# A change to a kernel

A Trainium2 kernel in raw Bass. Each change is traced through the code before it is run; then its result is given, and at the end why.

## The kernel

This version passes the check below. Parts that the changes do not touch are left out, as marked.

~~~python
from contextlib import ExitStack
import numpy as np
import concourse.bass as bass
from concourse import mybir
ALU = mybir.AluOpType
ACT = mybir.ActivationFunctionType
AX_X = mybir.AxisListType.X
F32 = mybir.dt.float32
F16 = mybir.dt.float16
BF16 = mybir.dt.bfloat16
I32 = mybir.dt.int32
P = 128
# ... lines 13 to 17 left out
def build_program(nc, t):
    B, S, D = t["x"].shape
    H = t["w1a"].shape[1]
# ... lines 21 to 23 left out
    KD = D // P
    KH = H // P
    TB = S // P
    PAIRS = B * TB // 2
    NW = float(H * D)
    assert TB == 4 and KD == 2 and KH == 8 and S == 512 and A == 64 and B % 2 == 0
    with ExitStack() as ctx:
        def sb(name, shape, dt=F32):
            return ctx.enter_context(nc.sbuf_tensor(name, shape, dt))
        def sem(name):
            return ctx.enter_context(nc.semaphore(name))
        def sems(name, n):
            return [sem(f"{name}{k}") for k in range(n)]
        def wait(eng, s, n):
            if isinstance(n, int) and n <= 0:
                return
            eng.wait_ge(s, n)
        psum = ctx.enter_context(nc.psum_tensor("banks", [P, 8, 512], F32))
        def bank(k, n=1):
            return psum[:, k, :] if n == 1 else psum[:, k:k + n, :]
        def bank16(k, dt):
            return psum[:, k, :].bitcast(dt)
        id32 = sb("id32", [P, P])
        id16 = sb("id16", [P, P], F16)
        idb = sb("idb", [P, P], BF16)
        ones = sb("ones", [P, P])
        nhalf = sb("nhalf", [P, 2])
        ids_sb = sb("ids_sb", [1, 2 * B], I32)
# ... lines 52 to 64 left out
        taps = sb("taps", [P, KH, 3])
        convb = sb("convb", [P, KH])
# ... lines 67 to 70 left out
        xtok = sb("xtok", [P, TB, D])
        xT = sb("xT", [P, KD, S])
# ... lines 73 to 84 left out
        z = [sb(f"z{k}", [P, 2, D]) for k in range(2)]
        amz = sb("amz", [P, 2, 2])[:, :, 0]
        sz = sb("sz", [P, 2, 2])[:, :, 0]
        qsz = [sb(f"qsz{k}", [P, 2]) for k in range(2)]
        dqz = [sb(f"dqz{k}", [P, 2]) for k in range(2)]
        rz = sb("rz", [P, 2, D])
        qshi = sb("qshi", [P, 2], BF16)
        qsr1 = sb("qsr1", [P, 2])
        qsmid = sb("qsmid", [P, 2], BF16)
        qsr2 = sb("qsr2", [P, 2])
        qc = sb("qc", [P, 2, 3, 3], BF16)
        qT = [sb(f"qT{k}", [P, 2, KD, P], BF16) for k in range(2)]
        qcT = [sb(f"qcT{k}", [P, 2, P], BF16) for k in range(2)]
        g1 = [sb(f"g1_{k}", [P, H]) for k in range(2)]
        am1 = [sb(f"am1_{k}", [P, 1]) for k in range(2)]
        s1 = [sb(f"s1_{k}", [P, 1]) for k in range(2)]
        qs1 = [sb(f"qs1_{k}", [P, 1]) for k in range(2)]
        dq1 = [[sb(f"dq1_{r}_{k}", [P, 1]) for k in range(2)] for r in range(2)]
        r1 = [sb(f"r1_{k}", [P, H]) for k in range(2)]
# ... lines 104 to 114 stand in the diff
        s_raw = sems("s_raw", 4)
        s_wsum = sem("s_wsum")
        s_wtot = sem("s_wtot")
        s_wsc = sem("s_wsc")
        s_low = sem("s_low")
        s_tern = sems("s_tern", 4)
        s_b1 = sem("s_b1")
        s_b1dram = sem("s_b1dram")
        s_b9 = sem("s_b9")
        s_b9z = sem("s_b9z")
        s_ids = sem("s_ids")
        s_ldT = sem("s_ldT")
        s_ldx = sem("s_ldx")
        s_ldw2 = sem("s_ldw2")
        s_ldgb = sem("s_ldgb")
        s_hmm = sem("s_hmm")
        s_relu = sem("s_relu")
        s_admm = sem("s_admm")
        s_xx = sem("s_xx")
# ... lines 134 to 161 left out
        scratch = nc.dram_tensor("x_after_layer0", (B, P, TB, D), F32, kind="Internal").ap()
        b1_scratch = nc.dram_tensor("b1_parts", (3, P, KH), BF16, kind="Internal").ap()
        xb_flat = xb[:, :, :, :].rearrange("p n a d -> p (n a d)")
# ... lines 165 to 182 left out
        g2, r2, q2T = g1, r1, q1T
# ... lines 184 to 218 left out
        p_am2 = sem("p_am2")
        p_s2 = sem("p_s2")
        p_qs2 = sems("p_qs2", TB)
        p_r2 = sems("p_r2", TB)
        p_t2 = sems("p_t2", TB)
        p_q2T = sems("p_q2T", TB)
        p_dn = sems("p_dn", TB)
        p_o = sems("p_o", TB)
        p_st = sems("p_st", 2)
        def in_slot(i, sp, lag, n):
            k = sp - lag
            if isinstance(i, int) and not 0 <= 2 * i + k < n:
                return None
            return 2 * i + k, k % 2, i + (k - k % 2) // 2
        def item(ap, n):
            return ap[bass.ds(n, 1)].squeeze(0)
        def pair(n):
            return n, n % 2, n // 2
        def on(op, b, *k):
# ... lines 238 to 252 stand in the diff
        x_tiles = t["x"].rearrange("b (t p) d -> b p t d", p=P)
        xT_tiles = t["xT"].rearrange("(k p) (b s) -> b p k s", p=P, b=B)
        cw1_all = t["cw1"].rearrange("l (k p) a -> l p k a", p=P)
        out_tiles = t["out"].rearrange("b (t p) d -> b t p d", p=P)
        wl_all = t["cwl1"].rearrange("l (k p) o -> l p k o", p=P)
        block = ctx.enter_context(nc.Block())
        @block.sync
# ... lines 260 to 265 stand in the diff
            def load_adapter_in(b):
# ... lines 267 to 273 stand in the diff
                lang = language(b)
                wait(sp, s_admm, s)
                sp.dma_start(cw2[0:A, :], item(t["cw2"], lang)).then_inc(s_ldw2, 16)
# ... lines 277 to 283 stand in the diff
            def slot(i, sp_):
                if not isinstance(i, int) or 0 <= i < B - 1:
                    if sp_ == 0:
                        load_adapter_in(i + 1)
                    else:
                        load_tokens(i + 1, 2 * i + 2)
                if (c := in_slot(i, sp_, 3, PAIRS)):
                    n, par, h = c
                    sp.wait_ge(s_x1[1], n + 1)
                    sp.dma_start(item(scratch, h)[:, 2 * par:2 * par + 2, :], x1[par][:, :, :]) \
                        .then_inc(s_st1[par], 16)
            def load2(b):
                par = b % 2
                sp.wait_ge(s_st1[0], 16 * (b + 1))
                sp.wait_ge(s_st1[1], 16 * (b + 1))
                wait(sp, p_xT[1], b - 1)
                sp.dma_start(x2[par][:, :, :], scratch[b]).then_inc(p_ldx[par], 16)
                subj = sp.value_load(ids_sb[0:1, bass.ds(b + B, 1)], min_val=0, max_val=NS - 1)
                wait(sp, p_lin[1], b - 1)
                sp.dma_start(wl1[par][:, :, :], item(wl_all, subj)).then_inc(p_ldw[par], 16)
# ... lines 304 to 313 left out
            def slot2(s):
# ... lines 315 to 326 left out
            slot(0, 0)
            slot(0, 1)
            slot(1, 0)
            slot(1, 1)
            for i in range(2, B - 1):
                slot(i, 0)
                slot(i, 1)
            slot(B - 1, 0)
            slot(B - 1, 1)
            load2(0)
            slot(B, 0)
            slot(B, 1)
            slot(B + 1, 0)
            for s in range(B + 3):
                slot2(s)
            sp.wait_ge(p_st[0], 32 * B)
            sp.wait_ge(p_st[1], 32 * B)
        @block.scalar
        def _(act):
            names = ["w1a", "w2a", "w1b", "w2b"]
            def load_weights(n):
                act.dma_start(raw[n].rearrange("p (k h) -> p k h", k=[KD, KH][n % 2]),
                              t[names[n]].rearrange("(k p) h -> p k h", p=P)).then_inc(s_raw[n], 16)
            def weight_sum(n):
                act.wait_ge(s_raw[n], 16)
# ... lines 352 to 369 stand in the diff
                    n, par, h = a2
                    act.wait_ge(s_qsz, n + 1)
                    wait(act, s_zT, n)
                    for k in range(2):
                        ins = act.activation(rz[:, k, :], z[par][:, k, :], ACT.Copy, scale=qsz[par][:, k:k + 1],
                                             bias=ROUND)
                    ins.then_inc(s_rz, 1)
                def untranspose_z():
                    n, par, h = a2
                    act.wait_ge(s_zT, n + 1)
                    if isinstance(n, int) and n < 2:
                        act.wait_ge(s_b9z, 3)
                    wait(act, s_up[1], n - 1)
                    act.activation(qT[par][:, :, :, :].rearrange("p a k c -> p (a k c)"),
                                   bank16(BANK_QT, F16)[:, 0:512], ACT.Copy, bias=-OFFSET)
                    act.activation(qcT[par][0:9, :, :].rearrange("p a c -> p (a c)"),
                                   bank16(BANK_QT, BF16)[0:9, 512:768], ACT.Copy).then_inc(s_qT, 1)
                second = isinstance(i, int) and (i, sp) == (1, 0)
                coming = a1 if second else in_slot(i, sp, -1, PAIRS) if sp == 1 else None
                if isinstance(i, int) and (i, sp) == (0, 1):
# ... lines 390 to 415 left out
            def adapter_hidden(a1):
                n, par, h = a1
                act.wait_ge(s_hmm, h + 1)
                act.wait_ge(s_ldT, 48 * (h + 1))
                wait(act, s_admm, n)
                act.activation(hT[0:A, :], bank(BANK_AD)[0:A, :], ACT.Relu, bias=cb1[:, 0:1]).then_inc(s_relu, 1)
            def gelu(b_, k):
# ... lines 423 to 426 left out
                act.activation(g1[k][:, :], bank(BANK_UP + 2 * k, 2), ACT.Gelu,
# ... lines 428 to 431 left out
                wait(act, s_dn[k], n)
                act.activation(q1T[k][:, :, :].rearrange("p k c -> p (k c)"),
                               bank16(BANK_T1, F16)[:, :], ACT.Copy, bias=-OFFSET).then_inc(s_q1T[k], 1)
            def lead(b, k):
                act.wait_ge(p_xT[k], b + 1)
                wait(act, p_lin[k], b)
                act.activation(x2T[:, 2 * k:2 * k + 2, :, :].rearrange("p a k c -> p (a k c)"),
                               bank(BANK_X), ACT.Copy).then_inc(p_xTe[k], 1)
            def lead_q(b):
                act.wait_ge(p_yT, b + 1)
                wait(act, p_up, KH * (b - 1))
                act.activation(yT[b % 2][:, :, :], bank16(BANK_Y, F16).rearrange("p (k s) -> p k s", k=KD),
                               ACT.Copy, bias=-OFFSET).then_inc(p_yTe, 1)
            def lead_scales(b):
                act.wait_ge(p_bc, b + 1)
                wait(act, p_a, KH * (b - 1))
                act.activation(dqb[b % 2][:, :], bank(BANK_X), ACT.Copy).then_inc(p_bce, 1)
            def last_tap(b, f):
# ... lines 450 to 455 stand in the diff
                act.wait_ge(p_cT[k], b + 1)
                wait(act, p_r2[(k + 2) % TB], b + 1 if k >= 2 else b)
                act.activation(g2[k % 2][:, :], bank(BANK_C, 2), ACT.Silu).then_inc(p_silu[k], 1)
            def round2(b, k):
                act.wait_ge(p_qs2[k], b + 1)
                wait(act, p_t2[(k + 2) % TB], b + 1 if k >= 2 else b)
                act.activation(r2[k % 2][:, :], g2[k % 2][:, :], ACT.Copy, scale=qs2[k % 2][:, 0:1],
                               bias=ROUND).then_inc(p_r2[k], 1)
            def untranspose2(b, k):
                act.wait_ge(p_t2[k], b + 1)
                wait(act, p_dn[(k + 2) % TB], b + 1 if k >= 2 else b)
                act.activation(q2T[k % 2][:, :, :].rearrange("p k c -> p (k c)"),
                               bank16(BANK_T2, F16)[:, :], ACT.Copy, bias=-OFFSET).then_inc(p_q2T[k], 1)
            def seam():
                slot(B, 0)
                gelu(pair(PAIRS - 1), 0)
                lead(0, 0)
                untranspose(pair(PAIRS - 2), 0)
                gelu(pair(PAIRS - 1), 1)
                lead(0, 1)
                untranspose(pair(PAIRS - 2), 1)
                untranspose(pair(PAIRS - 1), 0)
                untranspose(pair(PAIRS - 1), 1)
            def slot2(s):
                on(lead_scales, s - 1)
                on(round2, s - 3, 0)
                on(last_tap, s - 2, 6)
                on(silu, s - 3, 2)
                on(last_tap, s - 2, 7)
                on(lead_q, s - 1)
                on(lead, s, 0)
                on(untranspose2, s - 3, 0)
                on(last_tap, s - 1, 0)
                on(last_tap, s - 1, 1)
                on(silu, s - 3, 3)
                on(untranspose2, s - 3, 1)
                on(lead, s, 1)
                on(round2, s - 3, 2)
                on(last_tap, s - 1, 2)
                on(last_tap, s - 1, 3)
                on(silu, s - 2, 0)
                on(untranspose2, s - 3, 2)
                on(last_tap, s - 1, 4)
# ... lines 499 to 512 stand in the diff
                if isinstance(n, int) and n <= 0:
                    return
                pool.wait_ge(s, n)
                if not isinstance(n, int):
                    pool.nop(nofuse=True)
            pool.memset(ones[:, :], 1.0).then_inc(s_ones, 1)
            pool.memset(nhalf[:, :], -0.5).then_inc(s_ident, 1)
# ... lines 520 to 526 stand in the diff
                def split_scales():
                    n, par, h = a2
                    wait(pool, s_zT, n)
                    pwait(s_qsz, n + 1)
                    q = qsz[par]
                    pool.tensor_copy(qshi[:, :], q[:, :]).then_inc(s_split[0], 1)
                    pool.wait_ge(s_split[0], n + 1)
                    pool.tensor_tensor(qsr1[:, :], q[:, :], qshi[:, :], ALU.subtract).then_inc(s_split[1], 1)
                    pool.tensor_copy(qc[:, :, 0, :], qshi[:, :].unsqueeze(2).to_broadcast([P, 2, 3]))
                    pwait(s_split[1], n + 1)
                    pool.tensor_copy(qsmid[:, :], qsr1[:, :]).then_inc(s_split[2], 1)
                    pool.wait_ge(s_split[2], n + 1)
                    pool.tensor_tensor(qsr2[:, :], qsr1[:, :], qsmid[:, :], ALU.subtract).then_inc(s_split[3], 1)
                    pool.tensor_copy(qc[:, :, 1, :], qsmid[:, :].unsqueeze(2).to_broadcast([P, 2, 3]))
                    pwait(s_split[3], n + 1)
                    pool.tensor_copy(qc[:, :, 2, :], qsr2[:, :].unsqueeze(2).to_broadcast([P, 2, 3])) \
                        .then_inc(s_qc, 1)
                def scale_of_up():
                    n, par, h = a2
                    if isinstance(i, int) and (i, sp) == (0, 1):
                        pool.wait_ge(s_wsc, 1)
# ... lines 548 to 557 left out
                def residual():
                    n, par, h = a1
                    pwait(s_ldx, 16 * (h + 1))
                    pool.tensor_tensor(xb[:, bass.ds(n, 1), :, :].squeeze(1), xtok[:, 2 * par:2 * par + 2, :],
# ... lines 562 to 574 left out
            def round1(b_, k):
                n, par, h = b_
                wait(pool, s_t1[k], n)
                pwait(s_qs1[k], n + 1)
                pool.tensor_scalar(r1[k][:, :], g1[k][:, :], qs1[k][:, 0:1], ROUND, ALU.mult, ALU.add) \
                    .then_inc(s_r1[k], 1)
                pwait(s_x1[k], n - 1)
                pool.tensor_scalar(dq1[par][k][:, :], s1[k][:, :], ws[:, 1:2], 0.0, ALU.mult, ALU.add) \
                    .then_inc(s_dq1[k], 1)
            def round_y(b, k):
                wait(pool, p_yT, b)
                pool.wait_ge(p_qsy, b + 1)
                for j in (2 * k, 2 * k + 1):
                    ins = pool.tensor_scalar(ry[:, j, :], y[:, j, :], qsy[:, j:j + 1], ROUND, ALU.mult, ALU.add)
                ins.then_inc(p_ry[k], 1)
            def spread_of_up(b):
                wait(pool, p_bc, b)
                pool.wait_ge(p_sy, b + 1)
                pool.tensor_scalar(dqy[:, :], sy, ws[:, 2:3], 0.0, ALU.mult, ALU.add).then_inc(p_dqy, 1)
            def scale_of_down(b, k):
                wait(pool, p_o[k], b)
                pool.wait_ge(p_s2, TB * b + k + 1)
# ... lines 597 to 602 stand in the diff
            def tap_sum(b, q):
                c = conv[b % 2]
                pool.wait_ge(p_first, KH * b + 2 * q + 2)
                pool.wait_ge(p_mid, KH * b + 2 * q + 2)
                pool.tensor_tensor(c[:, 2 * q:2 * q + 2, :], c[:, 2 * q:2 * q + 2, :],
                                   mid[q % 2][:, :, :], ALU.add).then_inc(p_sum, 1)
            def round2(b, k):
                wait(pool, p_t2[(k + 2) % TB], b + 1 if k >= 2 else b)
                pool.wait_ge(p_qs2[k], b + 1)
                pool.tensor_scalar(r2[k % 2][:, :], g2[k % 2][:, :], qs2[k % 2][:, 0:1], ROUND,
                                   ALU.mult, ALU.add).then_inc(p_r2[k], 1)
            def seam():
                slot(B, 0)
                slot(B, 1)
                slot2(0)
            def slot2(s):
                on(middle_tap, s - 1, 3)
                on(round2, s - 3, 3)
                on(scale_of_down, s - 3, 3)
                on(tap_sum, s - 1, 1)
                on(spread_of_up, s)
                on(middle_tap, s - 1, 4)
                on(round_y, s, 1)
                on(round_y, s, 0)
                on(middle_tap, s - 1, 5)
                on(tap_sum, s - 1, 2)
                on(middle_tap, s - 1, 6)
                on(middle_tap, s - 1, 7)
                on(round2, s - 2, 1)
                on(scale_of_down, s - 2, 0)
                on(tap_sum, s - 1, 3)
                on(middle_tap, s, 0)
                on(scale_of_down, s - 2, 1)
                on(middle_tap, s, 1)
                on(scale_of_down, s - 2, 2)
                on(tap_sum, s, 0)
                on(middle_tap, s, 2)
            run(slot, seam, slot2, pool)
        @block.vector
# ... lines 642 to 661 stand in the diff
                    n[0] += 1
# ... lines 663 to 669 stand in the diff
                done(dve.tensor_copy(hi, full))
                done(dve.tensor_tensor(rest, full, hi, ALU.subtract))
                done(dve.tensor_copy(mid, rest))
                done(dve.tensor_tensor(rest2, rest, mid, ALU.subtract))
                dve.tensor_copy(low, rest2).then_inc(s_b1, 1)
            def slot(i, sp):
                a1, a2, b_, c_ = (in_slot(i, sp, lag, PAIRS) for lag in range(4))
                def add_adapted():
                    n, par, h = a1
                    dve.wait_ge(s_admm, n + 1)
                    dve.wait_ge(s_ldx, 16 * (h + 1))
                    dve.tensor_tensor(xx[:, :, :], xtok[:, 2 * par:2 * par + 2, :],
                                      bank(BANK_AD).rearrange("p (a d) -> p a d", a=2), ALU.add).then_inc(s_xx, 1)
                def statistics():
                    n, par, h = a1
                    dve.wait_ge(s_xx, n + 1)
                    dve.bn_stats(stats[:, 0, :], xx[:, 0, :])
                    dve.bn_stats(stats[:, 1, :], xx[:, 1, :]).then_inc(s_stats, 1)
                def mean_variance():
# ... lines 689 to 726 left out
                if isinstance(i, int) and (i, sp) == (1, 0):
                    if b_:
                        absmax1(b_, 0)
                    if a1:
                        ternary(1)
# ... lines 732 to 802 left out
            def final1(c_, k):
# ... lines 804 to 808 left out
                dve.scalar_tensor_tensor(out=x1[par][:, k, :], in0=bank(BANK_DN)[:, k * D:(k + 1) * D],
                                         scalar=dq1[par][k][:, 0:1], in1=xb[:, bass.ds(n, 1), k, :].squeeze(1),
# ... lines 811 to 815 left out
            def linear(b, k):
# ... lines 817 to 820 left out
                dve.tensor_tensor(y[:, 2 * k:2 * k + 2, :], bank(BANK_Y).rearrange("p (a d) -> p a d", a=2),
                                  bl1[par][:, :].unsqueeze(1).to_broadcast([P, 2, D]), ALU.add) \
                    .then_inc(p_y[k], 1)
            def absmax_y(b):
                dve.wait_ge(p_y[1], b + 1)
                dve.tensor_reduce(amy, y[:, :, :], AX_X, ALU.max, apply_absolute_value=True) \
                    .then_inc(p_amy, 1)
            def scale_y(b):
                wait(dve, p_dqy, b)
                dve.wait_ge(p_amy, b + 1)
                dve.tensor_scalar(sy, amy, QEPS, 1.0 / QMAX, ALU.max, ALU.mult).then_inc(p_sy, 1)
            def inverse_y(b):
                dve.wait_ge(p_sy, b + 1)
                wait(dve, p_ry[0], b)
                wait(dve, p_ry[1], b)
                dve.reciprocal(qsy[:, :], sy).then_inc(p_qsy, 1)
            def dequant(b, f):
                dve.wait_ge(p_up, KH * b + f + 1)
                dve.wait_ge(p_bce, b + 1)
                wait(dve, p_mid, KH * (b - 1) + f + 1)
# ... lines 841 to 846 stand in the diff
                dve.scalar_tensor_tensor(out=conv[b % 2][:, f, :], in0=apad[:, f, 0:S],
                                         scalar=taps[:, f, 0:1], in1=bank(BANK_U + f % 2),
                                         op0=ALU.mult, op1=ALU.add).then_inc(p_first, 1)
            def absmax2(b, k):
                dve.wait_ge(p_silu[k], b + 1)
                dve.tensor_reduce(am2[k % 2][:, :], g2[k % 2][:, :], AX_X, ALU.max, apply_absolute_value=True) \
                    .then_inc(p_am2, 1)
            def scale2(b, k):
                n = TB * b + k + 1
                dve.wait_ge(p_am2, n)
                wait(dve, p_dq2, n - 2)
                dve.tensor_scalar(s2[k % 2][:, :], am2[k % 2][:, :], QEPS, 1.0 / QMAX, ALU.max, ALU.mult) \
                    .then_inc(p_s2, 1)
            def inverse2(b, k):
                dve.wait_ge(p_s2, TB * b + k + 1)
                wait(dve, p_r2[(k + 2) % TB], b + 1 if k >= 2 else b)
                dve.reciprocal(qs2[k % 2][:, :], s2[k % 2][:, :]).then_inc(p_qs2[k], 1)
            def final2(b, k):
# ... lines 865 to 868 left out
                dve.scalar_tensor_tensor(out=o2[k % 2][:, :], in0=bank(BANK_D2)[:, (k % 2) * D:(k % 2 + 1) * D],
                                         scalar=dq2[k][:, 0:1], in1=xr[b % 2][:, k, :],
                                         op0=ALU.mult, op1=ALU.add).then_inc(p_o[k], 1)
            def seam():
                slot(B, 0)
                absmax1(pair(PAIRS - 1), 0)
                scale1(pair(PAIRS - 1), 0)
                inverse1(pair(PAIRS - 1), 0)
                linear(0, 0)
                final1(pair(PAIRS - 2), 0)
                absmax1(pair(PAIRS - 1), 1)
                scale1(pair(PAIRS - 1), 1)
                inverse1(pair(PAIRS - 1), 1)
# ... lines 882 to 885 left out
                final1(pair(PAIRS - 2), 1)
                ternary(2)
                pads()
                final1(pair(PAIRS - 1), 0)
                final1(pair(PAIRS - 1), 1)
# ... lines 891 to 893 left out
            def slot2(s):
# ... lines 895 to 906 left out
                if s == 1:
                    ternary(3)
# ... lines 909 to 912 left out
                on(dequant, s - 1, 5)
                on(inverse_y, s)
                on(absmax2, s - 2, 0)
                on(first_tap, s - 1, 4)
                on(scale2, s - 2, 0)
                on(inverse2, s - 2, 0)
                on(first_tap, s - 1, 5)
                on(final2, s - 3, 2)
                on(dequant, s - 1, 6)
                on(absmax2, s - 2, 1)
                on(dequant, s - 1, 7)
                on(scale2, s - 2, 1)
                on(inverse2, s - 2, 1)
                on(first_tap, s - 1, 6)
                on(first_tap, s - 1, 7)
                on(absmax2, s - 2, 2)
                on(dequant, s, 0)
                on(dequant, s, 1)
# ... lines 931 to 954 stand in the diff
                n, par, h = a1
                pe.wait_ge(s_ldT, 48 * (h + 1))
                wait(pe, s_xx, n)
                for k in range(KD):
                    ins = pe.matmul(bank(BANK_AD)[0:A, :], cw1[:, k, :], xT[:, k, :],
                                    start=(k == 0), stop=(k == KD - 1))
                ins.then_inc(s_hmm, 1)
            def adapter_out(a1):
                n, par, h = a1
                pe.wait_ge(s_relu, h + 1)
                pe.wait_ge(s_ldw2, 32 * (h + 1))
                wait(pe, s_xx, n)
                for k in range(2):
                    c = (2 * par + k) * P
                    ins = pe.matmul(bank(BANK_AD)[:, k * D:(k + 1) * D], hT[:, c:c + P], cw2[:, :],
                                    start=True, stop=True)
                ins.then_inc(s_admm, 1)
            def transpose_z(a2):
                n, par, h = a2
# ... lines 974 to 979 stand in the diff
                        pe.transpose(bank16(BANK_QT, F16)[:, (k * KD + c) * P:(k * KD + c + 1) * P],
                                     r16[:, k, 2 * c * P:2 * (c + 1) * P:2], id16[:, :])
                for k in range(2):
                    ins = pe.transpose(bank16(BANK_QT, BF16)[0:9, 512 + k * P:512 + (k + 1) * P],
                                       qc[:, k, :, :].rearrange("p i j -> p (i j)"), idb[:, :])
                ins.then_inc(s_zT, 1)
            def up1(b_, k):
                n, par, h = b_
                q, c = qT[par], qcT[par]
                if isinstance(n, int) and (n, k) == (0, 0):
                    pe.wait_ge(s_tern[0], 1)
                    pe.wait_ge(s_b9, 48)
                pe.wait_ge(s_qT, n + 1)
                wait(pe, s_gelu[k], n)
                for m in range(2):
                    o = bank(BANK_UP + 2 * k + m)
                    for j in range(KD):
                        pe.matmul(o, q[:, k, j, :], w_up0[:, j, m * 512:(m + 1) * 512], start=(j == 0), stop=False)
                    ins = pe.matmul(o, c[:, k, :], bias9b[:, m * 512:(m + 1) * 512], start=False, stop=True)
                ins.then_inc(s_up[k], 1)
            def transpose1(c_, k):
# ... lines 1001 to 1007 stand in the diff
                for c in range(KH):
                    ins = pe.transpose(bank16(BANK_T1, F16)[:, c * P:(c + 1) * P],
                                       r16[:, 2 * c * P:2 * (c + 1) * P:2], id16[:, :])
                ins.then_inc(s_t1[k], 1)
            def down1(c_, k):
                n, par, h = c_
                pe.wait_ge(s_q1T[k], n + 1)
                wait(pe, s_x1[1 - k], n if k == 0 else n + 1)
                for c in range(KH):
                    ins = pe.matmul(bank(BANK_DN)[:, k * D:(k + 1) * D], q1T[k][:, c, :], w_dn0[:, c, :],
                                    start=(c == 0), stop=(c == KH - 1))
                ins.then_inc(s_dn[k], 1)
            def slot(i, sp):
                a1, a2, b_, c_ = (in_slot(i, sp, lag, PAIRS) for lag in range(4))
                second = isinstance(i, int) and (i, sp) == (1, 0)
                coming = a1 if second else in_slot(i, sp, -1, PAIRS) if sp == 1 else None
                if isinstance(i, int) and (i, sp) == (0, 1):
                    coming = None
                if second:
# ... lines 1027 to 1032 stand in the diff
                        adapter_out(a1)
                    if a2:
                        transpose_z(a2)
                    return
                if b_:
                    up1(b_, 0)
                if c_:
                    transpose1(c_, 0)
                if a1:
                    adapter_out(a1)
                if b_:
                    up1(b_, 1)
                if c_:
                    transpose1(c_, 1)
                if a2:
                    transpose_z(a2)
                if c_:
                    down1(c_, 0)
                if coming:
                    adapter_in(coming)
                if c_:
                    down1(c_, 1)
            def transpose_x(b, k):
                par = b % 2
                pe.wait_ge(p_ldx[par], 16 * (b // 2 + 1))
# ... lines 1058 to 1063 stand in the diff
                for a in range(2):
                    for j in range(KD):
                        c = (a * KD + j) * P
                        ins = pe.transpose(bank(BANK_X)[:, c:c + P], x2[par][:, 2 * k + a, j * P:(j + 1) * P],
                                           id32[:, :])
                ins.then_inc(p_xT[k], 1)
            def linear(b, k):
                par = b % 2
                pe.wait_ge(p_xTe[k], b + 1)
                pe.wait_ge(p_ldw[par], 32 * (b // 2 + 1))
                if k == 0:
                    if b == 0:
                        pe.wait_ge(s_qT, PAIRS)
                    wait(pe, p_yTe, b)
                else:
                    pe.wait_ge(p_y[0], b + 1)
                for a in range(2):
                    for j in range(KD):
                        ins = pe.matmul(bank(BANK_Y)[:, a * D:(a + 1) * D], x2T[:, 2 * k + a, j, :],
# ... lines 1083 to 1095 left out
            def spread_scales(b):
                pe.wait_ge(p_dqy, b + 1)
                pe.wait_ge(p_xTe[1], b + 1)
                for k in range(TB):
                    ins = pe.transpose(bank(BANK_X)[:, k * P:(k + 1) * P],
                                       dqy[:, k:k + 1].to_broadcast([P, P]), id32[:, :])
                ins.then_inc(p_bc, 1)
            def up(b, f):
                if b == 0 and f == 0:
                    pe.wait_ge(s_gelu[0], PAIRS)
                    pe.wait_ge(s_gelu[1], PAIRS)
# ... lines 1107 to 1109 left out
                for k in range(KD):
                    ins = pe.matmul(bank(BANK_U + f % 2), w_up1[:, k, f * P:(f + 1) * P],
                                    yT[b % 2][:, k, :], start=(k == 0), stop=(k == KD - 1))
                ins.then_inc(p_up, 1)
            def transpose_conv(b, k):
# ... lines 1115 to 1119 left out
                for f in range(KH):
                    ins = pe.transpose(bank(BANK_C + f // KT)[:, (f % KT) * P:(f % KT + 1) * P],
                                       conv[b % 2][:, f, k * P:(k + 1) * P], id32[:, :])
# ... lines 1123 to 1134 left out
            def down2(b, k):
                if b == 0 and k == 0:
                    pe.wait_ge(s_x1[1], PAIRS)
# ... lines 1138 to 1143 left out
                for f in range(KH):
                    ins = pe.matmul(bank(BANK_D2)[:, (k % 2) * D:(k % 2 + 1) * D], q2T[k % 2][:, f, :],
                                    w_dn1[:, f, :], start=(f == 0), stop=(f == KH - 1))
                ins.then_inc(p_dn[k], 1)
            def seam():
                slot(B, 0)
                up1(pair(PAIRS - 1), 0)
                transpose_x(0, 0)
                transpose1(pair(PAIRS - 2), 0)
                up1(pair(PAIRS - 1), 1)
                linear(0, 0)
                transpose_x(0, 1)
                transpose1(pair(PAIRS - 2), 1)
                down1(pair(PAIRS - 2), 0)
                linear(0, 1)
                down1(pair(PAIRS - 2), 1)
                transpose1(pair(PAIRS - 1), 0)
                spread_scales(0)
                transpose1(pair(PAIRS - 1), 1)
                transpose_y(0)
                down1(pair(PAIRS - 1), 0)
                down1(pair(PAIRS - 1), 1)
            def slot2(s):
# ... lines 1167 to 1170 left out
                on(up, s - 1, 1)
                on(linear, s, 0)
                on(transpose2, s - 3, 1)
                on(transpose_x, s, 1)
                on(down2, s - 3, 0)
                on(up, s - 1, 2)
                on(up, s - 1, 3)
                on(linear, s, 1)
                on(transpose_conv, s - 2, 0)
                on(transpose2, s - 3, 2)
                on(down2, s - 3, 1)
                on(up, s - 1, 4)
                on(up, s - 1, 5)
                on(transpose_conv, s - 2, 1)
                on(transpose2, s - 3, 3)
                on(down2, s - 3, 2)
                on(spread_scales, s)
                on(up, s - 1, 6)
                on(transpose_conv, s - 2, 2)
# ... lines 1190 to 1206 stand in the diff
    import concourse.bacc as bacc
    from concourse.bass_utils import run_bass_kernel_spmd
    def lay(a):
        return np.ascontiguousarray(a)
    x = np.asarray(x)
    B, S, D = x.shape
    arrays = {
        "x": lay(x),
        "xT": lay(x.reshape(B * S, D).T),
        "ids0": lay(np.asarray(itok_B_0_8).reshape(1, B)),
        "ids1": lay(np.asarray(itok_B_0_7).reshape(1, B)),
        "cw1": lay(L0_cond_W1),
        "cb1": lay(np.asarray(L0_cond_b1)[:, :, None]),
        "cw2": lay(L0_cond_W2),
        "cb2": lay(L0_cond_b2),
        "gamma": lay(L0_cond_gamma),
        "beta": lay(L0_cond_beta),
        "w1a": lay(np.asarray(L0_ffn_W1).T),
        "b1a": lay(np.asarray(L0_ffn_b1).reshape(P, -1)),
# ... lines 1226 to 1230 left out
        "taps": lay(np.asarray(L1_ffn_conv_w)[:, 0, :]),
        "convb": lay(np.asarray(L1_ffn_conv_b).reshape(-1, P).T),
        "w2b": lay(np.asarray(L1_ffn_w2).T),
        "ident": np.eye(P, dtype=np.float32),
# ... lines 1235 to 1239 left out
    t["out"] = nc.dram_tensor("out_y", (B, S, D), F32, kind="ExternalOutput").ap()
# ... lines 1241 to 1243 left out
~~~

## The check

Each version is built for the chip and then run in the instruction-level simulator with its race detector on. The run must end, and the outputs must be finite and agree with the reference within bounds. A version can fail by a data race, a semaphore race, a deadlock, NaN or inf, wrong values, a read of memory that it has not written, or a refusal by the build. The simulator fills memory that was never written with NaN and refuses most reads of bytes that still belong to an earlier tile.

## Change 1, to the kernel above

~~~diff
--- before.py
+++ after.py
@@ -104,11 +104,13 @@
         q1T = [sb(f"q1T{k}", [P, KH, P], BF16) for k in range(2)]
         xb = sb("xb", [P, PAIRS, 2, D])
         lowb = 2 * [r1[0][:, :].bitcast(BF16)] + [xb[:, 0:2, :, :].rearrange("p n a d -> p (n a d)").bitcast(BF16)]
-        junk = r1[1][:, :].bitcast(BF16)
+        junk = xb[:, PAIRS - 2:PAIRS, :, :].rearrange("p n a d -> p (n a d)").bitcast(BF16)
         x1 = [sb(f"x1_{k}", [P, 2, D]) for k in range(2)]
         BANK_AD, BANK_DN, BANK_QT, BANK_UP, BANK_T1 = 0, 1, 2, 3, 7
-        BANK_W = [7, 1, 7, 1]
+        BANK_W = [7, 1, 0, 0]
         s_const = sem("s_const")
+        s_id = sem("s_id")
+        s_taps = sem("s_taps")
         s_ident = sem("s_ident")
         s_ones = sem("s_ones")
         s_hone = sem("s_hone")
@@ -238,15 +240,10 @@
             if 0 <= b < B:
                 op(b, *k)
         def run(slot, seam, slot2, eng, after=()):
-            for k in range(6):
+            for k in range(2 * B):
                 slot(k // 2, k % 2)
                 if k in after:
                     after[k]()
-            for i in range(3, B - 1):
-                slot(i, 0)
-                slot(i, 1)
-            slot(B - 1, 0)
-            slot(B - 1, 1)
             seam()
             for s in range(1, B + 3):
                 slot2(s)
@@ -260,6 +257,8 @@
         def _(sp):
             sp.dma_start(ids_sb[:, 0:B], t["ids0"]).then_inc(s_ids, 16)
             sp.dma_start(ids_sb[:, B:2 * B], t["ids1"]).then_inc(s_ids, 16)
+            sp.dma_start(xT[:, :, :], xT_tiles[0]).then_inc(s_ldT, 16)
+            sp.dma_start(xtok[:, :, :], x_tiles[0]).then_inc(s_ldx, 16)
             sp.wait_ge(s_ids, 32)
             def language(b):
                 return sp.value_load(ids_sb[0:1, bass.ds(b, 1)], min_val=0, max_val=L - 1)
@@ -267,7 +266,8 @@
                 wait(sp, s_hmm, b)
                 wait(sp, s_relu, b)
                 lang = language(b)
-                sp.dma_start(xT[:, :, :], item(xT_tiles, b)).then_inc(s_ldT, 16)
+                if b:
+                    sp.dma_start(xT[:, :, :], xT_tiles[b]).then_inc(s_ldT, 16)
                 sp.dma_start(cw1[:, :, :], item(cw1_all, lang)).then_inc(s_ldT, 16)
                 sp.dma_start(cb1[:, :], item(t["cb1"], lang)).then_inc(s_ldT, 16)
             def load_tokens(b, s):
@@ -277,7 +277,8 @@
                 sp.dma_start(cw2[A:A + 1, :], t["cb2"][bass.ds(lang, 1), :]).then_inc(s_ldw2, 16)
                 wait(sp, s_xx, s)
                 wait(sp, s_xb, s)
-                sp.dma_start(xtok[:, :, :], item(x_tiles, b)).then_inc(s_ldx, 16)
+                if b:
+                    sp.dma_start(xtok[:, :, :], x_tiles[b]).then_inc(s_ldx, 16)
                 wait(sp, s_z, s)
                 sp.dma_start(gam[:, :], t["gamma"][bass.ds(lang, 1), :].to_broadcast([P, D])).then_inc(s_ldgb, 16)
                 sp.dma_start(bet[:, :], t["beta"][bass.ds(lang, 1), :].to_broadcast([P, D])).then_inc(s_ldgb, 16)
@@ -352,18 +353,18 @@
                 if n:
                     act.wait_ge(s_wsum, n)
                 act.activation(junk, raw[n], ACT.Abs, accum_out=wsum[:, n:n + 1]).then_inc(s_wsum, 1)
-            act.dma_start(id32[:, :], t["ident"]).then_inc(s_const, 16)
+            act.dma_start(id32[:, :], t["ident"]).then_inc(s_id, 16)
             load_weights(0)
             act.dma_start(b1c[:, :], t["b1a"]).then_inc(s_const, 16)
             act.dma_start(b2f[:, :], t["b2a"].to_broadcast([P, D])).then_inc(s_const, 16)
-            act.dma_start(taps[:, :, :], t["taps"].rearrange("(k p) j -> p k j", p=P)).then_inc(s_const, 16)
-            act.dma_start(convb[:, :], t["convb"]).then_inc(s_const, 16)
-            weight_sum(0)
-            act.wait_ge(s_const, 80)
+            act.wait_ge(s_id, 16)
             act.activation(id16[:, :], id32[:, :], ACT.Copy)
             act.activation(idb[:, :], id32[:, :], ACT.Copy).then_inc(s_ident, 1)
+            weight_sum(0)
             act.wait_ge(s_ldT, 48)
             load_weights(1)
+            act.dma_start(taps[:, :, :], t["taps"].rearrange("(k p) j -> p k j", p=P)).then_inc(s_taps, 16)
+            act.dma_start(convb[:, :], t["convb"]).then_inc(s_taps, 16)
             def slot(i, sp):
                 a1, a2, b_, c_ = (in_slot(i, sp, lag, PAIRS) for lag in range(4))
                 def round_z():
@@ -450,6 +451,7 @@
                 act.wait_ge(p_a, KH * b + f + 1)
                 if b == 0 and f == 0:
                     act.wait_ge(p_pad, 1)
+                    act.wait_ge(s_taps, 32)
                 act.activation(bank(BANK_U + f % 2), apad[:, f, 2:S + 2], ACT.Copy,
                                scale=taps[:, f, 2:3]).then_inc(p_last, 1)
             def silu(b, k):
@@ -499,14 +501,12 @@
                 on(last_tap, s - 1, 5)
                 on(silu, s - 2, 1)
                 on(untranspose2, s - 3, 3)
-            def after_first():
+            def load_layer1():
                 load_weights(2)
                 load_weights(3)
-                weight_sum(1)
-                weight_sum(2)
-                weight_sum(3)
             adapter_hidden((0, 0, 0))
-            run(slot, seam, slot2, act, {0: after_first})
+            run(slot, seam, slot2, act, {0: load_layer1, 1: lambda: weight_sum(1),
+                                        4: lambda: weight_sum(2), 6: lambda: weight_sum(3)})
         @block.gpsimd
         def _(pool):
             def pwait(s, n):
@@ -520,7 +520,7 @@
             pool.memset(bias9b[:, :], 0.0).then_inc(s_b9z, 1)
             for k in range(2):
                 pool.memset(qcT[k][:, :, :], 0.0).then_inc(s_b9z, 1)
-            pool.wait_ge(s_const, 80)
+            pool.wait_ge(s_const, 32)
             pool.wait_ge(s_ident, 2)
             def slot(i, sp):
                 a1, a2, b_, c_ = (in_slot(i, sp, lag, PAIRS) for lag in range(4))
@@ -597,6 +597,8 @@
                 pool.tensor_scalar(dq2[k][:, :], s2[k % 2][:, :], ws[:, 3:4], 0.0, ALU.mult, ALU.add) \
                     .then_inc(p_dq2, 1)
             def middle_tap(b, f):
+                if b == 0 and f == 0:
+                    pool.wait_ge(s_taps, 32)
                 pool.wait_ge(p_a, KH * b + f + 1)
                 pool.tensor_scalar(mid[f // 2 % 2][:, f % 2, :], apad[:, f, 1:S + 1], taps[:, f, 1:2],
                                    convb[:, f:f + 1], ALU.mult, ALU.add).then_inc(p_mid, 1)
@@ -642,20 +644,24 @@
         def _(dve):
             dve.memset(hT[A:A + 1, :], 1.0).then_inc(s_hone, 1)
             def weight_scale(n):
-                dve.wait_ge(s_wtot, n + 1)
+                dve.wait_ge(s_wtot, n + 1 if n < 2 else 4)
                 dve.tensor_scalar(ws[:, n:n + 1], psum[:, BANK_W[n], n:n + 1], 1.0 / NW, QEPS, ALU.mult, ALU.max) \
                     .then_inc(s_wsc, 1)
                 dve.wait_ge(s_wsc, 2 * n + 1)
                 dve.tensor_scalar(thr[:, n:n + 1], ws[:, n:n + 1], 0.5, None, ALU.mult)
                 dve.tensor_scalar(nthr[:, n:n + 1], ws[:, n:n + 1], -0.5, None, ALU.mult)
                 dve.reciprocal(iws[:, n:n + 1], ws[:, n:n + 1]).then_inc(s_wsc, 1)
-            def ternary(n):
+            def ternary_low(n):
                 dve.wait_ge(s_wsc, 2 * n + 2)
                 dve.wait_ge(s_raw[n], 16)
                 dve.tensor_scalar(lowb[n], raw[n], nthr[:, n:n + 1], None, ALU.is_lt).then_inc(s_low, 1)
+            def ternary_high(n):
                 dve.wait_ge(s_low, n + 1)
                 dve.scalar_tensor_tensor(out=tern[n][:, :], in0=raw[n], scalar=thr[:, n:n + 1],
                                          in1=lowb[n], op0=ALU.is_gt, op1=ALU.subtract).then_inc(s_tern[n], 1)
+            def ternary(n):
+                ternary_low(n)
+                ternary_high(n)
             def bias_parts():
                 n = [0]
                 def done(ins):
@@ -663,7 +669,7 @@
                     ins.then_inc(s_b1, 1)
                     dve.wait_ge(s_b1, n[0])
                 dve.wait_ge(s_wsc, 2)
-                dve.wait_ge(s_const, 80)
+                dve.wait_ge(s_const, 32)
                 full, rest, rest2 = (x[:, :] for x in b1rest)
                 hi, mid, low = (b1parts[:, j, :] for j in range(3))
                 done(dve.tensor_scalar(full, b1c[:, :], iws[:, 0:1], None, ALU.mult))
@@ -841,6 +847,8 @@
                 dve.tensor_tensor(apad[:, f, 1:S + 1], bank(BANK_U + f % 2), dqb[b % 2][:, :], ALU.mult) \
                     .then_inc(p_a, 1)
             def first_tap(b, f):
+                if b == 0 and f == 0:
+                    dve.wait_ge(s_taps, 32)
                 dve.wait_ge(p_last, KH * b + f + 1)
                 dve.wait_ge(p_a, KH * b + f + 1)
                 wait(dve, p_cT[TB - 1], b - 1)
@@ -931,24 +939,21 @@
                 on(final2, s - 3, 3)
                 on(scale2, s - 2, 2)
                 on(first_tap, s, 0)
-            def after_first():
-                weight_scale(1)
-            def after_second():
+            def scales_layer1():
                 weight_scale(2)
                 weight_scale(3)
             weight_scale(0)
             bias_parts()
-            ternary(0)
-            run(slot, seam, slot2, dve, {0: after_first, 1: after_second})
+            ternary_low(0)
+            run(slot, seam, slot2, dve, {0: lambda: ternary_high(0), 1: lambda: weight_scale(1),
+                                         2 * B - 1: scales_layer1})
         @block.tensor
         def _(pe):
-            def keep_busy(n):
-                for _ in range(n):
-                    pe.matmul(bank(BANK_UP + 3)[:, 0:P], ones[:, :], ones[:, :], start=True, stop=True)
             pe.wait_ge(s_ones, 1)
             def weight_total(n):
                 pe.wait_ge(s_wsum, n + 1)
-                wait(pe, s_wsc, 2 * n - 3)
+                if n >= 2:
+                    pe.wait_ge(s_xx, PAIRS)
                 pe.matmul(psum[:, BANK_W[n], n:n + 1], ones[:, :], wsum[:, n:n + 1], start=True, stop=True) \
                     .then_inc(s_wtot, 1)
             def adapter_in(a1):
@@ -974,6 +979,8 @@
                 pe.wait_ge(s_rz, n + 1)
                 pe.wait_ge(s_qc, n + 1)
                 wait(pe, s_qT, n)
+                if isinstance(n, int) and n == 0:
+                    pe.wait_ge(s_ident, 2)
                 r16 = rz[:, :, :].bitcast(F16)
                 for k in range(2):
                     for c in range(KD):
@@ -1001,7 +1008,7 @@
                 n, par, h = c_
                 if isinstance(n, int) and (n, k) == (0, 0):
                     pe.wait_ge(s_tern[1], 1)
-                    pe.wait_ge(s_wsc, 7)
+                    pe.wait_ge(s_wsc, 3)
                 pe.wait_ge(s_r1[k], n + 1)
                 wait(pe, s_q1T[1 - k], n if k == 0 else n + 1)
                 r16 = r1[k][:, :].bitcast(F16)
@@ -1027,6 +1034,7 @@
                     if b_:
                         up1(b_, 0)
                         up1(b_, 1)
+                    weight_total(1)
                     if coming:
                         adapter_in(coming)
                     if a1:
@@ -1058,6 +1066,7 @@
                 if k == 0:
                     if b == 0:
                         pe.wait_ge(s_xx, PAIRS)
+                        pe.wait_ge(s_wsc, 7)
                     wait(pe, p_bce, b)
                 else:
                     pe.wait_ge(p_xTe[0], b + 1)
@@ -1190,17 +1199,13 @@
                 on(up, s - 1, 7)
                 on(transpose_y, s)
                 on(down2, s - 3, 3)
-            def after_first():
-                weight_total(1)
-            def after_second():
-                keep_busy(8)
+            def totals_layer1():
                 weight_total(2)
                 weight_total(3)
             pe.wait_ge(s_hone, 1)
             weight_total(0)
-            pe.wait_ge(s_ident, 2)
             adapter_in((0, 0, 0))
-            run(slot, seam, slot2, pe, {0: after_first, 1: after_second})
+            run(slot, seam, slot2, pe, {2 * B - 1: totals_layer1})
 def kernel(x, itok_B_0_8, itok_B_0_7, L0_cond_W1, L0_cond_b1, L0_cond_W2, L0_cond_b2, L0_cond_gamma,
            L0_cond_beta, L0_ffn_W1, L0_ffn_b1, L0_ffn_W2, L0_ffn_b2, L1_cond_weight, L1_cond_bias,
            L1_ffn_w1, L1_ffn_conv_w, L1_ffn_conv_b, L1_ffn_w2):
~~~

### Trace

1. Hunks in order.
 - `junk` moves from `r1[1]` to `xb[:, PAIRS-2:PAIRS]`; `BANK_W` becomes [7, 1, 0, 0]; `s_id` and `s_taps` are added.
 - `run` becomes one loop over 2B slots.
 - SP issues the `xT` and `xtok` loads of batch 0 first; `if b:` skips them later (`s_ldT`, `s_ldx`).
 - ACT: identity on `s_id`; `s_const` shrinks to two DMAs; taps and convb go on `s_taps`; the weight sums move to after slots 1, 4 and 6.
 - Pool: waits `s_const` 32; `middle_tap` waits `s_taps`.
 - DVE: `weight_scale(2)` waits `s_wtot` 4; `ternary` is split; `first_tap` waits `s_taps`; the scales move to after slots 1 and 2B-1.
 - PE: `weight_total(1)` enters slot (1,0); totals 2 and 3 go after slot 2B-1; `keep_busy` and the early `s_ident` wait are removed; new waits appear in `transpose_z`, `transpose_x` and `weight_total`, and the `s_wsc` wait in `transpose1` is lowered from 7 to 3.

2. Loop. The old order was k=0..5, then i=3..B-2, then B-1. The new order is i=0..B-1, both halves. For B>=4 these agree. `in_slot` gives n=2i+sp-lag, so a1 is item k, a2 is k-1, b_ is k-2 and c_ is k-3.

3. Batch 0 loads. `s_ldT` receives 16 from the early `xT`, then 16+16 from cw1 and cb1, making 48, which `adapter_in` and ACT await. `s_ldx` receives 16. For b=1, `load_adapter_in` waits `s_hmm` 1 and `s_relu` 1, so no later increment can stand in for one of the first 48. The `xtok` load of b=1 waits `s_xx` 2 and `s_xb` 2. The early destinations are separate buffers with no earlier reader. Counts close.

4. Constants. `s_const` now receives b1c and b2f, 32; Pool and DVE `bias_parts` wait 32. `s_taps` receives two DMAs, 32. The first users are `last_tap(0,0)`, `middle_tap(0,0)` and `first_tap(0,0)`, each the first tap of its engine, and each waits 32. `convb` is read by the middle tap only. A remaining wait of 80 in an omitted line would hang, but no printed line has one.

5. Identity. ACT waits `s_id` 16, writes id16 and idb, and raises `s_ident`; Pool's `nhalf` memset supplies the other count. Does PE read an identity before that? `adapter_in`, `adapter_out` and `weight_total` use none. The first transpose is `transpose_z(0)`, which now has `pe.wait_ge(s_ident, 2)`. Later `id32` uses follow in PE order. Could an `nhalf` reader lose its order through PE? Pool keeps its own `pool.wait_ge(s_ident, 2)`; the reader of `nhalf` is not printed.

6. Weight 0. `weight_total(0)` writes bank 7 column 0 and DVE reads it. `ternary_low(0)` writes `lowb[0]`, that is `r1[0]`; `ternary_high(0)` waits `s_low` 1 after slot 0. Can Pool write `r1[0]` between? `round1(0,0)` needs `up1(0,0)`, which waits `s_tern[0]`, set by the high half. `s_low` then goes to 2 in `ternary(1)`, as `n + 1` expects.

7. Weight 1. ACT sums after slot (0,1), giving `s_wsum` 2. DVE stops after slot (0,1) at `s_wtot` 2. PE must reach `weight_total(1)` in slot (1,0), after both `up1(0,*)`. Those need `s_qT` 1 (ACT's slot (0,1)), `s_tern[0]` (DVE after slot 0) and `s_b9` 48 (from the bias parts before the loop). `transpose_z(0)` needs `s_rz` 1 and `s_qc` 1, both about a2=0 in slot (0,1). None comes after DVE's stop, so no cycle appears. DVE then raises `s_wsc` to 3 and 4, and `ternary(1)` waits 4.

8. Bank 1. `down1(0,0)` writes it after `transpose1(0,0)` on PE, which waits `s_wsc` 3. Count 3 is the `tensor_scalar` that read bank 1. Bank 7's read was count 1. The lower threshold is therefore enough, because totals 2 and 3 no longer use banks 7 and 1. `dq1` on Pool reads `ws[:,1:2]` after `s_qs1`, which DVE produces after its own wait on count 3.

9. Weights 2 and 3 in bank 0, which is BANK_AD. Item PAIRS-1 is a1 in slot k=2B-1; `adapter_out` writes bank 0 there and `add_adapted` reads it, raising `s_xx` to PAIRS. `weight_total(2)` waits `s_xx` PAIRS. No `adapter_in` follows, since `coming` would be item 2B. Could DVE read column 2 while PE writes column 3, the same-bank collision on the Trainium skill's PSUM page? DVE waits `s_wtot` 4 for both. The second `start=True` clears bits, not data, by that page, so column 2 survives. `transpose_x(0,0)` waits `s_wsc` 7, the later read. Closed.

10. Does that end stop hang? PE needs `s_wsum` 4, from ACT after slots 4 and 6. DVE waits for PE's totals only after its slot (B-1,1), which supplies `s_xx` PAIRS and the `final1` results PE needs there. No printed wait reaches into the seam. `ws[:,2:3]` and `ws[:,3:4]` are read after `p_sy` and `p_s2`, both produced after `weight_scale(3)`.

11. `junk`. Size: 2*2*256 fp32 = 1024 words, 2048 bf16, matching a raw weight's 2*1024 elements. Old `junk` in `r1[1]` would clash with `round1` once sums run after slots 4 and 6; this region avoids it. Does `residual` write items PAIRS-2 and PAIRS-1 before the last sum? Item 2B-2 is a1 in slot k=2B-2. The last sum follows ACT's slot 6. For B=8 the write is at slot 14. Between them Pool has `round1` of many items, gated by `s_qs1`, which comes from GELUs that ACT runs after slot 6. That orders the two.

12. For B=4 the write would be in slot 6 itself and could be overwritten by the sum. B is not printed. The general form of the old loops, `range(3, B - 1)` after six peeled slots, suggests a longer batch but does not prove it. Reads of `xb` at the tail come in `final1` of the last items, long after.

13. Could `raw` or a layer-1 buffer lie in the tail of `xb`? `xb_flat` is defined before omitted lines, so its users are unseen. `pads()` standing between `ternary(2)` and `final1(pair(PAIRS - 1), 0)` is consistent with a padded buffer over the front of `xb`, of 8*514=4112 words. That would need more than eight pairs, so B above 4. Such a buffer is first written in the seam, after all sums. This remains an inference.

14. Removed `keep_busy` wrote only scratch columns of bank 6 and had no semaphore. SBUF does not grow; two semaphores are added.

15. Weighing: printed waits close every moved bank, count and scratch buffer. The riskiest new access is the `junk` write over the last two `xb` pairs, closed for a long batch by `pwait(s_qs1[k], n + 1)` in Pool's `round1` ahead of the late residuals. The remaining risk is a batch of 4 or an unseen alias. The forecast is a pass.

Verdict before the run: it passes the check (chance of passing: 77 in 100).

### Result

The version passed the check. It also gave the right result on a Trainium2 chip.

## Why change 1 passed

A near version failed with a data race:

~~~text
RaceCondition: Single-core race (core 0)
WRITE(r1_1) without proper synchronization with prior op WRITE(r1_1) which is Activation instruction #43, but this WRITE is only synchronized with Activation instructions through #39.
Prior Instruction I-842 : ACT Activation wait:S[s_wsum]>=2 out=[dt.bfloat16@r1_1_set:[[2048, 128], [1, 2048]], dt.float32@wsum_set+2:[[4, 128], [1, 1]]] in=[dt.float32@raw_all_set+4096:[[8192, 128], [1, 2048]], 0, 1, 0] func=ActivationFunctionType.Abs  update:S[s_wsum]++1
[cut]
~~~

From that version to this one:

~~~diff
--- before.py
+++ after.py
@@ -105,5 +105,5 @@
         xb = sb("xb", [P, PAIRS, 2, D])
         lowb = 2 * [r1[0][:, :].bitcast(BF16)] + [xb[:, 0:2, :, :].rearrange("p n a d -> p (n a d)").bitcast(BF16)]
-        junk = r1[1][:, :].bitcast(BF16)
+        junk = xb[:, PAIRS - 2:PAIRS, :, :].rearrange("p n a d -> p (n a d)").bitcast(BF16)
         x1 = [sb(f"x1_{k}", [P, 2, D]) for k in range(2)]
         BANK_AD, BANK_DN, BANK_QT, BANK_UP, BANK_T1 = 0, 1, 2, 3, 7
@@ -645,5 +645,5 @@
             dve.memset(hT[A:A + 1, :], 1.0).then_inc(s_hone, 1)
             def weight_scale(n):
-                dve.wait_ge(s_wtot, n + 1)
+                dve.wait_ge(s_wtot, n + 1 if n < 2 else 4)
                 dve.tensor_scalar(ws[:, n:n + 1], psum[:, BANK_W[n], n:n + 1], 1.0 / NW, QEPS, ALU.mult, ALU.max) \
                     .then_inc(s_wsc, 1)
~~~

The easiest place to break was the scratch output of the late weight sums. The change runs `weight_sum(1)`, `weight_sum(2)` and `weight_sum(3)` after ACT's slots 1, 4 and 6; at the last two of these, Pool's `round1` can already be writing `r1`. With `junk = r1[1][:, :].bitcast(BF16)`, ACT's sum and Pool's `round1(b_, 1)` write the same bytes, and no printed wait of `round1` covers the latest sum.

The near version's message shows this: ACT I-842 waits `s_wsum` >= 2, reads `raw_all_set+4096` and writes `wsum_set+2`, so it is `weight_sum(2)`; its output is `r1_1`. The later write of `r1_1` is ordered only through Activation #39, while the sum is #43. The message does not name the later instruction; likely it is Pool's `round1(…, 1)`.

The line that keeps this version right is `junk = xb[:, PAIRS - 2:PAIRS, :, :]`: those bytes are first needed when `residual` reaches the last two pairs, and by then, in a batch longer than 4, Pool has passed `pwait(s_qs1[k], n + 1)` for items whose GELUs follow the last sum on ACT.

The other differing line, `n + 1 if n < 2 else 4`, makes DVE wait for both totals before reading bank 0, which `BANK_W` now gives to both. The near run does not show that hazard. That reason rests on the code and on the collision rule cited in step 9, not on the message.

The trace in hindsight. The forecast was right. Step 11 decided it: it named the `r1[1]` clash with `round1` and the wait that protects the new region; step 9 closed the shared bank 0.

Step 12's doubt about a batch of 4 is answered only for the batch that was run: with `{0: load_layer1, ... 6: lambda: weight_sum(3)}` the check found no race there. The size of B is still not printed, and the pass does not show that a batch of 4 would be safe. Step 13's possible alias of the tail of `xb` is an inference from left-out lines; the pass is consistent with it, and no layout is shown. Step 4's remark on a remaining wait of 80 rested on left-out lines; the run ended, so none blocks.

To carry over. When a computation is moved later among pipelined slots, check its discarded output too: the scratch bytes need an ordered gap from the pipeline's own writers at the new time, not just at the old one.
